# Tensor-engine schedule of the base product split into high and low passes, with matching order changes on the Vector and Scalar queues

A Trainium2 kernel in raw Bass, reviewed for correctness before it was run.

## The reference

~~~python
import numpy as np
import jax
import jax.numpy as jnp
def _softmax(x, axis=-1):
    return jax.nn.softmax(x, axis=axis)
def _gelu(x):
    return jax.nn.gelu(x, approximate=True)
def _silu(x):
    return jax.nn.silu(x)
def _sigmoid(x):
    return jax.nn.sigmoid(x)
def _layernorm(x, axis=-1, eps=1e-05):
    m = jnp.mean(x, axis=axis, keepdims=True)
    v = jnp.var(x, axis=axis, keepdims=True)
    return (x - m) / jnp.sqrt(v + eps)
def _scatter_add(tgt, idx, src, axis=0):
    return tgt.at[idx].add(src)
def _segment_sum(src, seg, n):
    return jax.ops.segment_sum(src, seg, n)
kernel_name = 'mk_adaln_ffn_d1_seqx_r8_664633'
def setup_inputs(seed: int=0):
    np.random.seed(seed)
    _w = jnp.asarray
    def _rec_inputs():
        import jax
        import jax.numpy as jnp
        _rk = jax.random.key(seed)
        x = -7.109e-05 + 0.9999 * jax.random.normal(jax.random.fold_in(_rk, 1), (64, 32, 512), jnp.float32)
        _lenS = 32 - jax.random.randint(jax.random.fold_in(_rk, 7), (64,), 0, max(1, 32 // 4) + 1, jnp.int32)
        _lenS2 = 32 - jax.random.randint(jax.random.fold_in(_rk, 8), (64,), 0, max(1, 32 // 4) + 1, jnp.int32)
        itok_B_0_30 = jax.random.randint(jax.random.fold_in(_rk, 11), (64,), 0, 31, jnp.int32)
        return (x, itok_B_0_30)
    x, itok_B_0_30 = _rec_inputs()
    def _L0_cond_setup():
        import jax, jax.numpy as jnp
        import numpy as np
        B, C, D, T, S = (64, 32, 32, 512, 32)
        key = jax.random.key(seed)
        k1, k2, k3 = jax.random.split(key, 3)
        x = jax.random.normal(k1, (B, C, T), dtype=jnp.float32)
        subjects = jax.random.randint(k2, (B,), 0, S, dtype=jnp.int64)
        weights = jax.random.normal(k3, (S, C, D), dtype=jnp.float32) * (1.0 / np.sqrt(C))
        return {'x': x, 'subjects': subjects, 'weights': weights}
    _L0_cond_all = _L0_cond_setup()
    _L0_cond_in = {k: v for k, v in _L0_cond_all.items() if k in ('weights',)}
    del _L0_cond_all
    def _L0_ffn_setup():
        import jax, jax.numpy as jnp
        import numpy as np
        RANKS = (8, 16, 32, 64)
        TOPK = 1
        SCALING = 1.0 / 4
        key = jax.random.key(seed)
        ks = jax.random.split(key, 7)
        D_IN, D_OUT, MAX_R, N_RANKS = (512, 512, 64, len(RANKS))
        B_, S_ = (4, 256)
        return {'hidden_states': jax.random.normal(ks[0], (B_, S_, D_IN), jnp.float32), 'W': jax.random.normal(ks[1], (D_OUT, D_IN), jnp.float32) * 0.02, 'b': jax.random.normal(ks[2], (D_OUT,), jnp.float32) * 0.02, 'A': jax.random.normal(ks[3], (MAX_R, D_IN), jnp.float32) * 0.02, 'B': jnp.zeros((D_OUT, MAX_R), jnp.float32) + jax.random.normal(ks[4], (D_OUT, MAX_R), jnp.float32) * 0.02, 'gate_w': jax.random.normal(ks[5], (N_RANKS, D_IN), jnp.float32) * 0.02, 'gate_b': jax.random.normal(ks[6], (N_RANKS,), jnp.float32) * 0.02}
    _L0_ffn_all = _L0_ffn_setup()
    _L0_ffn_in = {k: v for k, v in _L0_ffn_all.items() if k in ('W', 'b', 'A', 'B', 'gate_w', 'gate_b')}
    del _L0_ffn_all
    return {'x': x, 'itok_B_0_30': itok_B_0_30, 'L0_cond_weights': _L0_cond_in['weights'], 'L0_ffn_W': _L0_ffn_in['W'], 'L0_ffn_b': _L0_ffn_in['b'], 'L0_ffn_A': _L0_ffn_in['A'], 'L0_ffn_B': _L0_ffn_in['B'], 'L0_ffn_gate_w': _L0_ffn_in['gate_w'], 'L0_ffn_gate_b': _L0_ffn_in['gate_b']}
def reference(x, itok_B_0_30, L0_cond_weights, L0_ffn_W, L0_ffn_b, L0_ffn_A, L0_ffn_B, L0_ffn_gate_w, L0_ffn_gate_b):
    import jax
    import jax.numpy as jnp
    def _L0_cond_ref(x, subjects, weights):
        import jax, jax.numpy as jnp
        import numpy as np
        B, C, D, T, S = (64, 32, 32, 512, 32)
        w = weights[subjects]
        return jnp.einsum('bct,bcd->bdt', x, w)
    def _L0_ffn_ref(hidden_states, W, b, A, B, gate_w, gate_b):
        import jax, jax.numpy as jnp
        import numpy as np
        RANKS = (8, 16, 32, 64)
        TOPK = 1
        SCALING = 1.0 / 4
        bsz, seq, d_in = hidden_states.shape
        out = jnp.einsum('bsd,od->bso', hidden_states, W) + b
        x = hidden_states.reshape(-1, d_in)
        scores = x @ gate_w.T + gate_b
        probs = jax.nn.softmax(scores, axis=-1)
        routing_weights, selected = jax.lax.top_k(probs, TOPK)
        routing_weights = routing_weights / jnp.sum(routing_weights, axis=-1, keepdims=True)
        lora_outputs = jnp.stack([x @ A[:r, :].T @ B[:, :r].T for r in RANKS], axis=1)
        sel = jnp.take_along_axis(lora_outputs, selected[:, :, None], axis=1)
        final = jnp.sum(sel * routing_weights[:, :, None], axis=1)
        return out + final.reshape(bsz, seq, -1)
    x = x + _L0_ffn_ref(_L0_cond_ref(x, itok_B_0_30, L0_cond_weights), L0_ffn_W, L0_ffn_b, L0_ffn_A, L0_ffn_B, L0_ffn_gate_w, L0_ffn_gate_b)
    return x
_drawn_inputs = setup_inputs
def setup_inputs(seed=0):
    import zlib
    import numpy as np
    out = dict(_drawn_inputs(seed))
    spreads = {}
    factors = {'L0_ffn_b': 3.188, 'L0_ffn_gate_b': 27.801}
    for name, (base, spread) in spreads.items():
        noise = np.random.default_rng([zlib.crc32(name.encode()), seed]).standard_normal(out[name].shape)
        drawn = base * np.exp(spread * noise) if base else spread * noise
        out[name] = jnp.asarray(drawn.astype(out[name].dtype))
    for name, factor in factors.items():
        out[name] = (out[name] * factor).astype(out[name].dtype)
    return out
~~~

## The kernel before

This version passed the check below.

~~~python
import concourse.bass as bass
from concourse import mybir
from contextlib import ExitStack
def kernel_body(
    nc: bass.Bass,
    x: bass.AP,
    subject: bass.AP,
    cond_w: bass.AP,
    wag: bass.AP,
    lora_b: bass.AP,
    gate_b: bass.AP,
    out: bass.AP,
):
    f32 = mybir.dt.float32
    f32r = mybir.dt.float32r
    i32 = mybir.dt.int32
    ALU = mybir.AluOpType
    ACT = mybir.ActivationFunctionType
    AX = mybir.AxisListType
    P = 128
    NB, C, T = x.shape
    QB = P // C
    NG = NB // QB
    KT = T // P
    R = wag.shape[1] - T - gate_b.shape[1]
    NR = gate_b.shape[1]
    RANKS = (8, 16, 32, 64)
    COLS = T + R + NR
    HALF = T // 2
    BANK = 512
    TAIL = COLS - HALF
    UN = 4
    LAST = NG // UN - 1
    WARM = 12
    x_rows = x.rearrange("b c t -> (b c) t")
    out_rows = out.rearrange("b c t -> (b c) t")
    w_rows = cond_w.rearrange("s c d -> (s c) d")
    ctx = ExitStack()
    with ctx:
        def sb(name, shape, dt=f32):
            return ctx.enter_context(nc.sbuf_tensor(name, shape, dt))
        def pb(name, shape):
            return ctx.enter_context(nc.psum_tensor(name, shape, f32))
        def sem(name):
            return ctx.enter_context(nc.semaphore(name))
        x_sb = [sb(f"x_sb{i}", [P, T]) for i in range(UN)]
        out_sb = [sb(f"out_sb{i}", [P, T]) for i in range(2)]
        ids = sb("ids", [P, NG], i32)
        chan = sb("chan", [P, 1], i32)
        chan_f = sb("chan_f", [P, 1])
        rows = sb("rows", [P, NG], i32)
        w_gat = [sb(f"w_gat{i}", [P, C]) for i in range(UN)]
        w_bd = [sb(f"w_bd{i}", [P, P]) for i in range(UN)]
        wag_raw = sb("wag_raw", [P, KT, COLS])
        wag_hi = sb("wag_hi", [P, KT, COLS], f32r)
        wag_lo = sb("wag_lo", [P, KT, COLS], f32r)
        lb_raw = sb("lb_raw", [P, T])
        lb_sub = sb("lb_sub", [P, T])
        bt_hi = sb("bt_hi", [P, T], f32r)
        bt_lo = sb("bt_lo", [P, T], f32r)
        gate_bias = sb("gate_bias", [P, NR])
        ident = sb("ident", [P, P])
        set_limit = sb("set_limit", [P, R])
        set_bit = sb("set_bit", [P, NR])
        h_hi = [sb(f"h_hi{i}", [P, T], f32r) for i in range(UN)]
        h_lo = [sb(f"h_lo{i}", [P, T], f32r) for i in range(UN)]
        neg_score = sb("neg_score", [P, NR])
        neg_top = sb("neg_top", [P, 1])
        picked = sb("picked", [P, NR])
        chosen = sb("chosen", [P, 1])
        expd = sb("expd", [P, NR])
        expsum = sb("expsum", [P, 1])
        inv_sum = sb("inv_sum", [P, 1])
        exp_top = sb("exp_top", [P, 1])
        prob_top = sb("prob_top", [P, 1])
        inv_top = sb("inv_top", [P, 1])
        u_kept = sb("u_kept", [P, R])
        u_prob = sb("u_prob", [P, R])
        u_sel = [sb(f"u_sel{i}", [P, 2 * R]) for i in range(2)]
        u_hilo = sb("u_hilo", [P, P], f32r)
        u_one = sb("u_one", [P, P], f32r)
        h_ps = [pb(f"h_ps{i}", [P, T]) for i in range(2)]
        acc = [pb(f"acc{i}", [P, 2 * BANK]) for i in range(2)]
        u_ps = pb("u_ps", [P, BANK])
        Y0 = BANK - HALF
        U0 = Y0 + T
        S0 = U0 + R
        wag_in = [sem(f"wag_in{k}") for k in range(KT)]
        lb_in = sem("lb_in")
        gate_in = sem("gate_in")
        x_in = [sem(f"x_in{i}") for i in range(UN)]
        stored = [sem(f"stored{i}") for i in range(2)]
        last_stored = sem("last_stored")
        ids_in = sem("ids_in")
        chan_made = sem("chan_made")
        rows_made = sem("rows_made")
        gathered = [sem(f"gathered{i}") for i in range(UN)]
        w_ready = sem("w_ready")
        zeroed = sem("zeroed")
        ident_made = sem("ident_made")
        warmed = sem("warmed")
        sets_made = sem("sets_made")
        u_one_zeroed = sem("u_one_zeroed")
        u_one_set = sem("u_one_set")
        wag_hi_made = sem("wag_hi_made")
        wag_lo_made = sem("wag_lo_made")
        bt_hi_made = sem("bt_hi_made")
        bt_lo_made = sem("bt_lo_made")
        mixed = sem("mixed")
        h_hi_made = sem("h_hi_made")
        h_lo_made = sem("h_lo_made")
        tail_done = sem("tail_done")
        main_done = sem("main_done")
        top_made = sem("top_made")
        exp_done = sem("exp_done")
        rank_step = sem("rank_step")
        weigh_step = sem("weigh_step")
        u_sel_made = sem("u_sel_made")
        u_turned = sem("u_turned")
        u_copied = sem("u_copied")
        y_ready = sem("y_ready")
        added = sem("added")
        def at(n, r):
            return n + r // UN, r % UN
        def count(n, r):
            return n * UN + r
        block = ctx.enter_context(nc.Block())
        @block.sync
        def _(sp):
            def load_x(n, r):
                sp.dma_start(x_sb[r][:, :], x_rows[bass.ds(count(n, r) * P, P), :]).then_inc(x_in[r], 16)
            def store(n, r):
                sp.wait_ge(added, 2 * count(n, r) + 2)
                sp.dma_start(out_rows[bass.ds(count(n, r) * P, P), :], out_sb[r % 2][:, :]).then_inc(stored[r % 2], 16)
            def load_wag(k):
                sp.dma_start(wag_raw[:, k, :], wag[k * P:(k + 1) * P, :]).then_inc(wag_in[k], 16)
            sp.dma_start(ids[:, :], subject.unsqueeze(1).broadcast_to([QB, C, NG])).then_inc(ids_in, 16)
            for k in range(KT - 1):
                load_wag(k)
            load_x(0, 0)
            sp.wait_ge(wag_in[1], 16)
            load_x(0, 1)
            load_wag(KT - 1)
            sp.dma_start(lb_raw[:, :], lora_b[:, :]).then_inc(lb_in, 16)
            sp.dma_start(gate_bias[:, :], gate_b.to_broadcast([P, NR])).then_inc(gate_in, 16)
            load_x(0, 2)
            load_x(0, 3)
            with sp.Fori(0, LAST) as n:
                for r in range(UN):
                    store(n, r)
                    load_x(n + 1, r)
            for r in range(UN - 1):
                store(LAST, r)
            for half, cols in ((1, slice(HALF, T)), (2, slice(0, HALF))):
                sp.wait_ge(added, 2 * (NG - 1) + half)
                sp.dma_start(out_rows[(NG - 1) * P:NG * P, cols], out_sb[(NG - 1) % 2][:, cols]).then_inc(last_stored, 16)
            for i in range(2):
                sp.wait_ge(stored[i], 16 * (NG // 2 - (i == (NG - 1) % 2)))
            sp.wait_ge(last_stored, 32)
        @block.gpsimd
        def _(pool):
            for q in range(QB):
                pool.iota(chan[q * C:(q + 1) * C, :], pattern=[[0, 1]], base=0, channel_multiplier=1).then_inc(chan_made, 1)
            pool.wait_ge(chan_made, QB)
            pool.memset(ident[:, :], 0.0).then_inc(ident_made, 1)
            pool.wait_ge(ident_made, 1)
            pool.affine_select(out=ident[:, :], in_=ident[:, :], compare_op=ALU.not_equal, fill=1.0,
                               base=0, pattern=[[-1, P]], channel_multiplier=1).then_inc(ident_made, 1)
            pool.wait_ge(ident_made, 2)
            pool.wait_ge(rows_made, 1)
            for g in range(NG):
                if g >= UN:
                    pool.wait_ge(w_ready, QB * (g - UN + 1))
                pool.indirect_dma_start(w_gat[g % UN][:, :], None, w_rows,
                                        bass.IndirectOffsetOnAxis(ap=rows[:, g:g + 1], axis=0)).then_inc(gathered[g % UN], 16)
        @block.scalar
        def _(act):
            def spread(n, r, reused):
                act.wait_ge(gathered[r], 16 * (n + 1))
                if reused:
                    act.wait_ge(mixed, count(n, r) - UN + 1)
                for q in range(QB):
                    s = slice(q * C, (q + 1) * C)
                    act.activation(w_bd[r][s, s], w_gat[r][s, :], ACT.Copy).then_inc(w_ready, 1)
            def weights_high(k):
                act.wait_ge(wag_in[k], 16)
                act.activation(wag_hi[:, k, :], wag_raw[:, k, :], ACT.Copy).then_inc(wag_hi_made, 1)
            def h_high(n, r, reused):
                act.wait_ge(mixed, count(n, r) + 1)
                if reused:
                    act.wait_ge(main_done, count(n, r) - 2)
                act.activation(h_hi[r][:, :], h_ps[r % 2][:, :], ACT.Copy).then_inc(h_hi_made, 1)
            def exps(n, r):
                act.wait_ge(top_made, count(n, r) + 1)
                act.activation(expd[:, :], neg_score[:, :], ACT.Exp, bias=neg_top[:, 0:1], scale=-1.0,
                               accum_out=expsum[:, :]).then_inc(exp_done, 1)
            def u_out(n, r, reused):
                act.wait_ge(u_turned, count(n, r) + 1)
                if reused:
                    act.wait_ge(y_ready, 2 * count(n, r))
                act.activation(u_hilo[:, :], u_ps[:, 0:P], ACT.Copy).then_inc(u_copied, 1)
                act.activation(u_one[0:R, :], u_ps[0:R, 0:P], ACT.Copy).then_inc(u_copied, 1)
            act.wait_ge(zeroed, UN)
            act.activation(u_one[R:P, :], w_bd[UN - 1][R:P, :], ACT.Copy).then_inc(u_one_zeroed, 1)
            weights_high(0)
            weights_high(1)
            weights_high(2)
            act.wait_ge(gathered[0], 16)
            for q in range(QB // 2, QB):
                s = slice(q * C, (q + 1) * C)
                act.activation(w_bd[0][s, s], w_gat[0][s, :], ACT.Copy).then_inc(w_ready, 1)
            h_high(0, 0, False)
            weights_high(3)
            h_high(0, 1, False)
            spread(0, 2, False)
            act.wait_ge(lb_in, 16)
            act.activation(bt_hi[0:R, :], lb_raw[0:R, :], ACT.Copy).then_inc(bt_hi_made, 1)
            act.activation(bt_hi[R:P, :], lb_raw[0:R, :], ACT.Copy).then_inc(bt_hi_made, 1)
            exps(0, 0)
            act.activation(lb_sub[96:P, :].bitcast(f32r), lb_raw[96:P, :], ACT.Copy).then_inc(bt_hi_made, 1)
            act.activation(lb_sub[0:R, :].bitcast(f32r), lb_raw[0:R, :], ACT.Copy).then_inc(bt_hi_made, 1)
            def slot(n, r, h_reused, spread_reused, u_reused):
                h_high(*at(n, r + 1), h_reused)
                spread(*at(n, r + 2), spread_reused)
                u_out(*at(n, r - 1), u_reused)
                exps(*at(n, r))
            slot(0, 1, False, False, False)
            with act.Fori(0, LAST) as n:
                for r in range(2, 2 + UN):
                    slot(n, r, True, True, True)
            h_high(LAST, UN - 1, True)
            u_out(LAST, UN - 3, True)
            exps(LAST, UN - 2)
            u_out(LAST, UN - 2, True)
            exps(LAST, UN - 1)
            u_out(LAST, UN - 1, True)
        @block.tensor
        def _(pe):
            def mix(n, r, reused):
                pe.wait_ge(x_in[r], 16 * (n + 1))
                pe.wait_ge(w_ready, QB * (count(n, r) + 1))
                if reused:
                    pe.wait_ge(h_lo_made, count(n, r) - 1)
                for k in range(KT):
                    mm = pe.matmul(h_ps[r % 2][:, k * P:(k + 1) * P], x_sb[r][:, k * P:(k + 1) * P], w_bd[r][:, :],
                                   start=True, stop=True)
                mm.then_inc(mixed, 1)
            BANKS = {"tail": (slice(BANK, BANK + TAIL), slice(HALF, COLS)),
                     "head": (slice(Y0, BANK), slice(0, HALF))}
            def product(r, bank, h, w, first, last, made=None):
                to, cols = BANKS[bank]
                for k in range(KT):
                    if made is not None:
                        pe.wait_ge(made, k + 1)
                    mm = pe.matmul(acc[r % 2][:, to], h[r][:, k * P:(k + 1) * P], w[:, k, cols],
                                   start=first and k == 0, stop=last and k == KT - 1)
                return mm
            def main_tail(n, r, reused, fresh):
                pe.wait_ge(h_hi_made, count(n, r) + 1)
                if reused:
                    pe.wait_ge(added, 2 * count(n, r) - 3)
                product(r, "tail", h_hi, wag_hi, True, False, wag_hi_made if fresh else None)
                product(r, "tail", h_hi, wag_lo, False, False, wag_lo_made if fresh else None)
                pe.wait_ge(h_lo_made, count(n, r) + 1)
                product(r, "tail", h_lo, wag_hi, False, True).then_inc(tail_done, 1)
            def main_head_first(n, r, reused):
                if reused:
                    pe.wait_ge(added, 2 * count(n, r) - 2)
                product(r, "head", h_hi, wag_hi, True, False)
            def main_head_rest(n, r):
                product(r, "head", h_hi, wag_lo, False, False)
                product(r, "head", h_lo, wag_hi, False, True).then_inc(main_done, 1)
            def turn(n, r, reused):
                pe.wait_ge(u_sel_made, count(n, r) + 1)
                if reused:
                    pe.wait_ge(u_copied, 2 * count(n, r))
                pe.transpose(u_ps[:, 0:P], u_sel[r % 2][:, :], ident[:, :]).then_inc(u_turned, 1)
            def lora(n, r):
                for to, cols in ((slice(BANK, BANK + HALF), slice(HALF, T)), (slice(Y0, BANK), slice(0, HALF))):
                    for copies, (u, b) in enumerate(((u_hilo, bt_hi), (u_one, bt_lo))):
                        if cols.start == HALF:
                            pe.wait_ge(u_copied, 2 * count(n, r) + 1 + copies)
                        mm = pe.matmul(acc[r % 2][:, to], u[:, :], b[:, cols], start=False, stop=False,
                                       skip_group_check=True)
                    mm.then_inc(y_ready, 1)
            pe.wait_ge(ident_made, 2)
            for _ in range(WARM):
                mm = pe.matmul(acc[1][:, 0:P], ident[:, :], ident[:, :], start=True, stop=True)
            mm.then_inc(warmed, 1)
            mix(0, 0, False)
            mix(0, 1, False)
            main_tail(0, 0, False, True)
            def slot(n, r, reused):
                mix(*at(n, r + 1), True)
                main_tail(*at(n, r), reused, False)
                turn(*at(n, r - 1), reused)
                main_head_first(*at(n, r - 1), reused)
                main_head_rest(*at(n, r - 1))
                lora(*at(n, r - 1))
            mix(0, 2, True)
            main_tail(0, 1, False, False)
            turn(0, 0, False)
            main_head_first(0, 0, False)
            main_head_rest(0, 0)
            pe.wait_ge(bt_hi_made, 4)
            pe.wait_ge(bt_lo_made, 1)
            pe.wait_ge(u_one_set, 2)
            lora(0, 0)
            mix(0, 3, True)
            main_tail(0, 2, True, False)
            turn(0, 1, True)
            main_head_first(0, 1, False)
            main_head_rest(0, 1)
            lora(0, 1)
            with pe.Fori(0, LAST) as n:
                for r in range(3, 3 + UN):
                    slot(n, r, True)
            main_tail(LAST, UN - 1, True, False)
            turn(LAST, UN - 2, True)
            main_head_first(LAST, UN - 2, True)
            main_head_rest(LAST, UN - 2)
            lora(LAST, UN - 2)
            main_head_first(LAST, UN - 1, True)
            turn(LAST, UN - 1, True)
            main_head_rest(LAST, UN - 1)
            lora(LAST, UN - 1)
        @block.vector
        def _(dve):
            for i in range(UN):
                dve.memset(w_bd[i][:, :], 0.0).then_inc(zeroed, 1)
            dve.wait_ge(chan_made, QB)
            dve.tensor_copy(chan_f[:, :], chan[:, :]).then_inc(chan_made, 1)
            start = 0
            for j, end in enumerate(RANKS):
                dve.memset(set_limit[:, start:end], float(2 ** (NR - j))).then_inc(sets_made, 1)
                dve.memset(set_bit[:, j:j + 1], float(2 ** (NR - 1 - j))).then_inc(sets_made, 1)
                start = end
            dve.memset(lb_sub[64:96, :], 0.0).then_inc(sets_made, 1)
            dve.wait_ge(u_one_zeroed, 1)
            dve.memset(u_one[64:65, :].bitcast(f32), 1.0).then_inc(u_one_set, 1)
            dve.memset(u_one[96:97, :].bitcast(f32), 1.0).then_inc(u_one_set, 1)
            dve.wait_ge(chan_made, QB + 1)
            dve.wait_ge(ids_in, 16)
            dve.tensor_scalar(rows[:, :], ids[:, :], float(C), chan_f[:, 0:1], ALU.mult, ALU.add).then_inc(rows_made, 1)
            def h_low(n, r, reused):
                dve.wait_ge(h_hi_made, count(n, r) + 1)
                if reused:
                    dve.wait_ge(main_done, count(n, r) - 2)
                dve.tensor_tensor(h_lo[r][:, :], h_ps[r % 2][:, :], h_hi[r][:, :].bitcast(f32),
                                  ALU.subtract).then_inc(h_lo_made, 1)
            for k in range(KT):
                if k == 2:
                    dve.wait_ge(gathered[0], 16)
                    for q in range(QB // 2):
                        s = slice(q * C, (q + 1) * C)
                        dve.tensor_copy(w_bd[0][s, s], w_gat[0][s, :]).then_inc(w_ready, 1)
                if k == KT - 1:
                    dve.wait_ge(gathered[1], 16)
                    dve.wait_ge(w_ready, QB)
                    for q in range(QB):
                        s = slice(q * C, (q + 1) * C)
                        dve.tensor_copy(w_bd[1][s, s], w_gat[1][s, :]).then_inc(w_ready, 1)
                    h_low(0, 0, False)
                dve.wait_ge(wag_hi_made, k + 1)
                dve.tensor_tensor(wag_lo[:, k, :], wag_raw[:, k, :], wag_hi[:, k, :].bitcast(f32),
                                  ALU.subtract).then_inc(wag_lo_made, 1)
            RANK_STEPS = 3
            def rank(n, r):
                done = count(n, r) * RANK_STEPS
                dve.wait_ge(tail_done, count(n, r) + 1)
                dve.scalar_tensor_tensor(out=neg_score[:, :], in0=acc[r % 2][:, S0:S0 + NR], scalar=-1.0,
                                         in1=gate_bias[:, :], op0=ALU.mult, op1=ALU.subtract).then_inc(rank_step, 1)
                dve.wait_ge(rank_step, done + 1)
                dve.tensor_reduce(neg_top[:, :], neg_score[:, :], AX.X, ALU.min).then_inc(top_made, 1)
                dve.wait_ge(top_made, count(n, r) + 1)
                dve.scalar_tensor_tensor(out=picked[:, :], in0=neg_score[:, :], scalar=neg_top[:, 0:1],
                                         in1=set_bit[:, :], op0=ALU.is_le, op1=ALU.mult,
                                         accum_out=chosen[:, :]).then_inc(rank_step, 1)
                dve.wait_ge(rank_step, done + 2)
                dve.scalar_tensor_tensor(out=u_kept[:, :], in0=set_limit[:, :], scalar=chosen[:, 0:1],
                                         in1=acc[r % 2][:, U0:U0 + R], op0=ALU.is_gt, op1=ALU.mult).then_inc(rank_step, 1)
            WEIGH_STEPS = 6
            def weigh(n, r):
                done = count(n, r) * WEIGH_STEPS
                u = u_sel[r % 2]
                dve.wait_ge(exp_done, count(n, r) + 1)
                dve.reciprocal(inv_sum[:, :], expsum[:, :]).then_inc(weigh_step, 1)
                dve.tensor_reduce(exp_top[:, :], expd[:, :], AX.X, ALU.max).then_inc(weigh_step, 1)
                dve.wait_ge(weigh_step, done + 2)
                dve.tensor_scalar(prob_top[:, :], exp_top[:, :], inv_sum[:, 0:1], None, ALU.mult).then_inc(weigh_step, 1)
                dve.wait_ge(weigh_step, done + 3)
                dve.reciprocal(inv_top[:, :], prob_top[:, :]).then_inc(weigh_step, 1)
                dve.wait_ge(rank_step, (count(n, r) + 1) * RANK_STEPS)
                dve.tensor_scalar(u_prob[:, :], u_kept[:, :], prob_top[:, 0:1], None, ALU.mult).then_inc(weigh_step, 1)
                dve.wait_ge(weigh_step, done + 5)
                dve.tensor_scalar(u[:, 0:R].bitcast(f32r), u_prob[:, :], inv_top[:, 0:1], None,
                                  ALU.mult).then_inc(weigh_step, 1)
                dve.wait_ge(weigh_step, done + 6)
                dve.scalar_tensor_tensor(out=u[:, R:2 * R], in0=u_prob[:, :], scalar=inv_top[:, 0:1], in1=u[:, 0:R],
                                         op0=ALU.mult, op1=ALU.subtract).then_inc(u_sel_made, 1)
            def add(n, r, reused):
                if reused:
                    dve.wait_ge(stored[r % 2], (n * (UN // 2) + r // 2) * 16)
                for half, cols in ((1, slice(HALF, T)), (2, slice(0, HALF))):
                    dve.wait_ge(y_ready, 2 * count(n, r) + half)
                    dve.tensor_tensor(out_sb[r % 2][:, cols], acc[r % 2][:, Y0 + cols.start:Y0 + cols.stop],
                                      x_sb[r][:, cols], ALU.add).then_inc(added, 1)
            h_low(0, 1, False)
            dve.wait_ge(gate_in, 16)
            rank(0, 0)
            def slot(n, r, h_reused, out_reused):
                h_low(*at(n, r + 1), h_reused)
                rank(*at(n, r))
                weigh(*at(n, r))
                add(*at(n, r - 1), out_reused)
            weigh(0, 0)
            dve.wait_ge(bt_hi_made, 4)
            dve.wait_ge(sets_made, 2 * NR + 1)
            dve.tensor_tensor(bt_lo[:, :], lb_raw[:, :], lb_sub[:, :], ALU.subtract).then_inc(bt_lo_made, 1)
            slot(0, 1, False, False)
            slot(0, 2, True, False)
            with dve.Fori(0, LAST) as n:
                for r in range(3, 3 + UN):
                    slot(n, r, True, True)
            rank(LAST, UN - 1)
            weigh(LAST, UN - 1)
            add(LAST, UN - 2, True)
            add(LAST, UN - 1, True)
def kernel(x, itok_B_0_30, L0_cond_weights, L0_ffn_W, L0_ffn_b, L0_ffn_A, L0_ffn_B, L0_ffn_gate_w, L0_ffn_gate_b):
    import numpy as _np
    import concourse.bacc as _bacc
    from concourse import mybir as _mybir
    from concourse.bass_utils import run_bass_kernel_spmd as _run
    w, a, g = (_np.asarray(t) for t in (L0_ffn_W, L0_ffn_A, L0_ffn_gate_w))
    bt, b = _np.asarray(L0_ffn_B).T, _np.asarray(L0_ffn_b).reshape(1, -1)
    quadrant = 32
    gap = _np.zeros((quadrant - 1, b.shape[1]), b.dtype)
    lora_b = _np.concatenate([bt, b, gap, b, gap], axis=0)
    batches = 128 // x.shape[1]
    subject = _np.asarray(itok_B_0_30).reshape(-1, batches).T
    laid = {
        "x": _np.asarray(x),
        "subject": subject,
        "cond_w": _np.asarray(L0_cond_weights),
        "wag": _np.concatenate([w.T, a.T, g.T], axis=1),
        "lora_b": lora_b,
        "gate_b": _np.asarray(L0_ffn_gate_b).reshape(1, -1),
    }
    nc = _bacc.Bacc("TRN2", target_bir_lowering=False, num_devices=1)
    arrays, args = {}, []
    for name, t in laid.items():
        t = _np.ascontiguousarray(t)
        arrays[f"in_{name}_dram"] = t
        args.append(nc.dram_tensor(f"in_{name}_dram", t.shape, _mybir.dt.from_np(t.dtype), kind="ExternalInput").ap())
    args.append(nc.dram_tensor("out_0_dram", laid["x"].shape, _mybir.dt.from_np(laid["x"].dtype), kind="ExternalOutput").ap())
    kernel_body(nc, *args)
    r = _run(nc, [arrays], core_ids=[0])
    return r.results[0]["out_0_dram"]
~~~

## The change

The change keeps the tensor engine busy while it waits for the routing result of the previous group. Each group's head-column products with `h_hi` are issued one slot earlier, and the transpose of the previous group's LoRA activations goes between the high and low parts of the tail product. On the vector engine the residual add of the previous group now precedes the routing-weight chain, so its PSUM banks are freed sooner. The unused `warmed` semaphore goes away, and one bias-rounding copy on the scalar engine moves ahead of the first exponential.

~~~diff
--- before.py
+++ after.py
@@ -97,9 +97,8 @@
         gathered = [sem(f"gathered{i}") for i in range(UN)]
         w_ready = sem("w_ready")
         zeroed = sem("zeroed")
         ident_made = sem("ident_made")
-        warmed = sem("warmed")
         sets_made = sem("sets_made")
         u_one_zeroed = sem("u_one_zeroed")
         u_one_set = sem("u_one_set")
         wag_hi_made = sem("wag_hi_made")
@@ -215,10 +214,10 @@
             spread(0, 2, False)
             act.wait_ge(lb_in, 16)
             act.activation(bt_hi[0:R, :], lb_raw[0:R, :], ACT.Copy).then_inc(bt_hi_made, 1)
             act.activation(bt_hi[R:P, :], lb_raw[0:R, :], ACT.Copy).then_inc(bt_hi_made, 1)
+            act.activation(lb_sub[96:P, :].bitcast(f32r), lb_raw[96:P, :], ACT.Copy).then_inc(bt_hi_made, 1)
             exps(0, 0)
-            act.activation(lb_sub[96:P, :].bitcast(f32r), lb_raw[96:P, :], ACT.Copy).then_inc(bt_hi_made, 1)
             act.activation(lb_sub[0:R, :].bitcast(f32r), lb_raw[0:R, :], ACT.Copy).then_inc(bt_hi_made, 1)
             def slot(n, r, h_reused, spread_reused, u_reused):
                 h_high(*at(n, r + 1), h_reused)
                 spread(*at(n, r + 2), spread_reused)
@@ -254,22 +253,23 @@
                         pe.wait_ge(made, k + 1)
                     mm = pe.matmul(acc[r % 2][:, to], h[r][:, k * P:(k + 1) * P], w[:, k, cols],
                                    start=first and k == 0, stop=last and k == KT - 1)
                 return mm
-            def main_tail(n, r, reused, fresh):
+            def main_tail_high(n, r, reused):
                 pe.wait_ge(h_hi_made, count(n, r) + 1)
                 if reused:
                     pe.wait_ge(added, 2 * count(n, r) - 3)
-                product(r, "tail", h_hi, wag_hi, True, False, wag_hi_made if fresh else None)
-                product(r, "tail", h_hi, wag_lo, False, False, wag_lo_made if fresh else None)
+                product(r, "tail", h_hi, wag_hi, True, False)
+                product(r, "tail", h_hi, wag_lo, False, False)
+            def main_tail_low(n, r):
                 pe.wait_ge(h_lo_made, count(n, r) + 1)
                 product(r, "tail", h_lo, wag_hi, False, True).then_inc(tail_done, 1)
-            def main_head_first(n, r, reused):
+            def main_head_high(n, r, reused):
                 if reused:
                     pe.wait_ge(added, 2 * count(n, r) - 2)
                 product(r, "head", h_hi, wag_hi, True, False)
-            def main_head_rest(n, r):
                 product(r, "head", h_hi, wag_lo, False, False)
+            def main_head_low(n, r):
                 product(r, "head", h_lo, wag_hi, False, True).then_inc(main_done, 1)
             def turn(n, r, reused):
                 pe.wait_ge(u_sel_made, count(n, r) + 1)
                 if reused:
@@ -284,46 +284,48 @@
                                        skip_group_check=True)
                     mm.then_inc(y_ready, 1)
             pe.wait_ge(ident_made, 2)
             for _ in range(WARM):
-                mm = pe.matmul(acc[1][:, 0:P], ident[:, :], ident[:, :], start=True, stop=True)
-            mm.then_inc(warmed, 1)
+                pe.matmul(acc[1][:, 0:P], ident[:, :], ident[:, :], start=True, stop=True)
             mix(0, 0, False)
             mix(0, 1, False)
-            main_tail(0, 0, False, True)
-            def slot(n, r, reused):
+            pe.wait_ge(h_hi_made, 1)
+            product(0, "tail", h_hi, wag_hi, True, False, wag_hi_made)
+            product(0, "head", h_hi, wag_hi, True, False)
+            product(0, "tail", h_hi, wag_lo, False, False, wag_lo_made)
+            pe.wait_ge(h_lo_made, 1)
+            product(0, "tail", h_lo, wag_hi, False, True).then_inc(tail_done, 1)
+            product(0, "head", h_hi, wag_lo, False, False)
+            def slot(n, r, acc_reused, u_reused):
                 mix(*at(n, r + 1), True)
-                main_tail(*at(n, r), reused, False)
-                turn(*at(n, r - 1), reused)
-                main_head_first(*at(n, r - 1), reused)
-                main_head_rest(*at(n, r - 1))
+                main_tail_high(*at(n, r), acc_reused)
+                turn(*at(n, r - 1), u_reused)
+                main_tail_low(*at(n, r))
+                main_head_low(*at(n, r - 1))
                 lora(*at(n, r - 1))
+                main_head_high(*at(n, r), acc_reused)
             mix(0, 2, True)
-            main_tail(0, 1, False, False)
+            main_tail_high(0, 1, False)
+            main_tail_low(0, 1)
             turn(0, 0, False)
-            main_head_first(0, 0, False)
-            main_head_rest(0, 0)
+            main_head_low(0, 0)
+            main_head_high(0, 1, False)
             pe.wait_ge(bt_hi_made, 4)
             pe.wait_ge(bt_lo_made, 1)
             pe.wait_ge(u_one_set, 2)
             lora(0, 0)
-            mix(0, 3, True)
-            main_tail(0, 2, True, False)
-            turn(0, 1, True)
-            main_head_first(0, 1, False)
-            main_head_rest(0, 1)
-            lora(0, 1)
+            slot(0, 2, True, True)
             with pe.Fori(0, LAST) as n:
                 for r in range(3, 3 + UN):
-                    slot(n, r, True)
-            main_tail(LAST, UN - 1, True, False)
+                    slot(n, r, True, True)
+            main_tail_high(LAST, UN - 1, True)
+            main_tail_low(LAST, UN - 1)
             turn(LAST, UN - 2, True)
-            main_head_first(LAST, UN - 2, True)
-            main_head_rest(LAST, UN - 2)
+            main_head_high(LAST, UN - 1, True)
+            main_head_low(LAST, UN - 2)
             lora(LAST, UN - 2)
-            main_head_first(LAST, UN - 1, True)
             turn(LAST, UN - 1, True)
-            main_head_rest(LAST, UN - 1)
+            main_head_low(LAST, UN - 1)
             lora(LAST, UN - 1)
         @block.vector
         def _(dve):
             for i in range(UN):
@@ -410,10 +412,10 @@
             rank(0, 0)
             def slot(n, r, h_reused, out_reused):
                 h_low(*at(n, r + 1), h_reused)
                 rank(*at(n, r))
+                add(*at(n, r - 1), out_reused)
                 weigh(*at(n, r))
-                add(*at(n, r - 1), out_reused)
             weigh(0, 0)
             dve.wait_ge(bt_hi_made, 4)
             dve.wait_ge(sets_made, 2 * NR + 1)
             dve.tensor_tensor(bt_lo[:, :], lb_raw[:, :], lb_sub[:, :], ALU.subtract).then_inc(bt_lo_made, 1)
~~~

## The check

The check is the build for the chip, then a run in the instruction-level simulator with its race detector on. The run must end, and the outputs must be finite and agree with the reference within bounds. The ways it can end:

A. it passes
B. a data race: two accesses to the same memory (SBUF, PSUM or DRAM) that nothing orders, a PSUM bank conflict among them
C. a semaphore race: a wait that different increments can meet, or an increment or clear that is not ordered with a wait and can change what the wait sees
D. deadlock or hang: instructions wait on each other for ever, whether the build finds the cycle, the simulator stops, or the run times out
E. NaN or inf turns up in an output or on the way
F. wrong values: finite, but they differ from the reference by more than the check allows
G. a read of memory that was never written or still holds another tile's data, or an access out of bounds
H. the build refuses the kernel: no space, an operand or instruction that the hardware rules do not allow, or a check of the builder such as low-precision accumulation
I. the chip stops the program with an error

## The review, before the run

Constants: NG=16, UN=4, LAST=3, HALF=256, COLS=580. In each `acc[i]` the head is columns 256–511 (bank 0) and the tail is columns 512–835 (bank 1). Below, g is the group number.

**Open accumulation groups (least trusted place).** `main_head_high(g)` now opens bank 0 of `acc[g%2]` at the end of slot g. `main_head_low(g)` closes it in slot g+1, sometimes across the `Fori` back edge.
- Between the two, PE writes `h_ps`, `u_ps`, both banks of the other `acc` for `lora(g-1)` or the tail of g+1, and nothing else in the open bank.
- The Trainium skill's PSUM page says a starting matmul clears written-bits over one 2 KiB bank in the quadrants it writes. No start flag therefore hits a half-finished head.
- In the prologue, group 0 interleaves head and tail starts, again in separate banks. Warm-up columns 0–127 of `acc[1]` are finished before group 1's head starts.
- The loop ends with `main_head_high` on h index 2 and `acc[0]`. It begins with `main_head_low(*at(n, 2))` on the same buffers.
- Every group gets hi·hi, hi·lo and lo·hi once in each bank. Group 15's head-high is in the epilogue, and group 14's is in the last loop slot.

**Reuse of `acc`.** The tail of g waits for `added >= 2g-3`, which is the first add half of g-2 (bank 1). The head of g waits for `2g-2`, the second half (bank 0).
- `rank(g-2)` also reads bank 1. `weigh(g-2)` waits for its `rank_step` before `add(g-2)` in the next DVE slot, so the `added` wait still covers it after the swap.
- While PE writes head g in bank 0, `rank(g)` reads bank 1. There is no bank conflict.
- `lora(g)` writes bank 1 only after `turn(g)` has seen `u_sel_made`, hence after `rank(g)`.

**`h_hi` and `h_lo`.** Group G reuses the buffers of G-4. Its writers wait for `main_done >= G-2`, which covers groups through G-3. `main_head_low` is the last PE reader of a group and carries the increment.

**DVE swap.** `add(g-1)` before `weigh(g)` depends on nothing from `weigh(g)`.
- `u_sel[g%2]` was last read by `turn(g-2)`. `add(g-2)` had already waited for that group's `y_ready`.
- `neg_score`, `neg_top` and `expsum` remain guarded by `exp_done` in `weigh(g-1)` before `rank(g)`, and by `top_made` before the next exponential.
- `u_prob` and `inv_top` are protected because ACT runs `u_out(g-1)`, which waits for `u_turned`, before `exps(g)`.

**Deadlock.** PE slot g needs `weigh(g-1)` at `turn(g-1)`.
- That comes after `add(g-2)`, fed by `lora(g-2)` in PE slot g-1, and after `exps(g-1)`, fed by `tail_done` of g-1 in the same earlier slot.
- In DVE slot g, `add(g-1)` needs `lora(g-1)`, which needs `u_out(g-1)`. ACT issues that before `exps(g)`, and `add(g-1)` does not wait on `weigh(g)`.
- Prologue: `wag_hi_made` reaches 4 after ACT's `h_high(0,0)`, which needs only `mix(0,0)`. `bt_lo` follows `weigh(0,0)`, which needs `tail_done` of 1, issued earlier on PE.
- Epilogue: the head of 15 needs `added >= 28` from `add(13)` in DVE slot 14. `turn(15)` needs `u_copied >= 30` from `u_out(14)`. Both are reachable.

**Counts.** `tail_done`, `main_done` and `u_turned` each total 16. `y_ready` and `added` each total 32. `bt_hi_made` is still 4 and its readers wait for 4. `warmed` had no waiter.

**Unwritten or early reads.** Group 0 waits for every `wag_hi_made` and `wag_lo_made` value, and later groups follow on the same queue. `main_head_low` relies on the `h_lo_made` wait already taken in `main_tail_low`. The moved `lb_sub[96:P, :]` copy still follows the `lb_in` wait and is disjoint from the memset rows 64–95.

**Numerics.** Terms, dtypes and the order of terms within each bank are unchanged.

Chances: A 93%, B 2%, C 1%, D 2%, E 0.3%, F 1%, G 0.3%, H 0.3%, I 0.1%.

Forecast: A

## The result

The version passed the check.

## Which parts matter

Each of these was run through the same check:

- the change without its part at lines 101 to 101 (from `warmed = sem("warmed")`) of the kernel before: passed the check
- the change without its part at lines 219 to 220 (from `exps(0, 0)`) of the kernel before: passed the check

## Why

The change moves tensor-engine work across slots, so the risks are an accumulation left open for longer, a PSUM bank taken too early, and a cycle between queues. Below, g is the group number.

**The head group stays open across a slot boundary.** In slots 2 to 14, `main_head_high` starts bank 0 of `acc[g%2]` at the end of slot g, and `main_head_low` of the same group closes it in slot g+1 (for g=14, in the epilogue).
- Between them the tensor engine starts groups only in `h_ps`, `u_ps` and the other `acc`: its bank 1, and for g=14 also its bank 0, where the epilogue starts the head of 15 before `main_head_low` of 14. The matmuls of `lora` carry `start=False`.
- No start clears the written-bits of the open bank, so the three products still add up.
- The last slot of the loop body has r=6, hence `h_hi[2]` and `acc[0]`. The first slot has r=3, and its `main_head_low` uses index 2 and `acc[0]`, so the buffers match over the back edge.
- Leaving out `main_head_high(LAST, UN - 1, True)` in the epilogue would have cost group 15 two of its three head products (not run).

**Bank 0 is taken a slot earlier.** The guard moved with the work: `pe.wait_ge(added, 2 * count(n, r) - 2)`.
- For g=2 it asks for 2, which is both halves of `add(0)`. For g=15 it asks for 28, which is every half through group 13.
- The first half of an add reads bank 1 and the second reads bank 0. A wait of 2g-3 suffices for the tail, but by itself it does not cover the second half, which reads bank 0.
- While the head of g is written, `rank(g)` may read bank 1 of the same tensor.

**The queues do not form a cycle.** In vector slot g, `add(g-1)` now stands before `weigh(g)`. It waits for `lora(g-1)` in tensor slot g.
- Before that `lora`, the tensor queue holds `turn(*at(n, r - 1), u_reused)`, which needs `weigh(g-1)`, and that stands ahead of `add(g-1)` on the vector queue.
- `lora(g-1)` also needs `u_out(g-1)`, which the scalar queue issues before `exps(g)`. Nothing on this path needs `weigh(g)`.
- Had the turn there been that of g, it would have waited for `weigh(g)`. That stands behind `add(g-1)`, which waits for a `lora` behind the turn: a hang (not run).

**Buffer reuse.** `main_done` still rides on the last product of a group to read `h_lo`, and `h_hi` is last read earlier on the same queue. The waits `main_done >= G-2` therefore still cover group G-4. `main_head_low` has no wait on `h_lo_made`, but `main_tail_low` of the same group (for group 0, the written-out `pe.wait_ge(h_lo_made, 1)`) took it earlier on that queue.

**Numerics.** Each bank still receives hi·hi, hi·lo and lo·hi in that order, so the sums are unchanged.

**What the runs decide.** The whole change passed. It also passed with the `warmed` declaration kept, and with the old place of the `lb_sub[96:P, :]` copy. Neither part is needed for the pass: no queue waits on `warmed`, and the fourth increment of `bt_hi_made` arrives in either order.

The tensor and vector reorderings were not run apart. By reading, the old order of `weigh` and `add` would work with the new tensor queue as well, since that order only frees the banks later (not run).

## On a chip

No run on a chip is shown. The Trainium skill's PSUM page says the chip raises no error when one group's start clears another's written-bits, so the longer-open head group rests on the code's bank layout and the simulator's comparison; whether the new order saves time rests on nothing shown.

## The review in hindsight

The forecast was right. The deciding step was to follow the head group across its new gap and list what the tensor engine writes there: "nothing else in the open bank". The review backed it with the match of buffers over the `Fori` back edge and with group 15's head in the epilogue.

The second deciding step was the cycle check, that "`add(g-1)` does not wait on `weigh(g)`". That is the one new way to hang that the vector swap opens.

Two phrases are loose. The list for the gap leaves out the head of 15, which starts in bank 0 of `acc[1]` while the head of 14 is open in `acc[0]`. The loop is said to begin with `main_head_low(*at(n, 2))`. The mix, both tail parts and the turn come before it in that slot. They touch other banks, so the conclusion stands.

## What to carry to other kernels

When an accumulation is split so that it stays open across other work or a loop's back edge, list every matmul and transpose in the gap by bank, with its start flag, and match the buffer indices at the end of the body with those at its start. When a write to a PSUM bank moves earlier, recompute its wait for the last reader of that very bank, with numbers for the first and last group. When two steps swap on one queue, check that what the step now in front waits for does not need the step now behind it.
